# A change to a kernel

A Trainium2 kernel in raw Bass. Each change is traced through the code before it is run; then its result is given, and at the end why.

## The inputs

The reference program's inputs, by name, type and shape:

~~~text
L0_attn_x: float32 [32, 256, 128]
L0_attn_Wq: float32 [128, 128]
L0_attn_bq: float32 [128]
L0_attn_Wk: float32 [128, 128]
L0_attn_bk: float32 [128]
L0_attn_Wv: float32 [128, 128]
L0_attn_bv: float32 [128]
L0_attn_Wo: float32 [128, 128]
L0_attn_bo: float32 [128]
L0_ffn_w_router: float32 [128, 8]
L0_ffn_w1: float32 [8, 128, 256]
L0_ffn_w3: float32 [8, 128, 256]
L0_ffn_w2: float32 [8, 256, 128]
L0_ffn_sw1: float32 [128, 256]
L0_ffn_sw3: float32 [128, 256]
L0_ffn_sw2: float32 [256, 128]
~~~

## The kernel

This version passes the check below. Parts that the changes do not touch are left out, as marked.

~~~python
from contextlib import ExitStack
import concourse.bass as bass
from concourse import mybir
F32 = mybir.dt.float32
F32R = mybir.dt.float32r
BF16 = mybir.dt.bfloat16
U32 = mybir.dt.uint32
ALU = mybir.AluOpType
ACT = mybir.ActivationFunctionType
AX = mybir.AxisListType
P = 128
BANK = 512
NJ = 4
ROWS = P // NJ
EPS = 1e-5
MASKED = -3.0e38
def program(nc, x, wq, bq, wk, bk, wv, bv, wo, bo, w_router, w1, w3, w2, sw1, sw3, sw2, out):
    B, S, D = x.shape
    E, _, HID = w1.shape
    HD = 8
    H = D // HD
    NG = H // NJ
    SEQS = 2
    T = SEQS * S
    NT = T // P
    QT = S // P
    GROUPS = B // SEQS
    NE = E + 1
    NH = HID // P
    STEPS = NE * NH
    PAIRS = NG * SEQS * NJ // 2
    UNITS = SEQS * 3
    SLOTS = 4
    SCALE = float(HD) ** -0.5
    ONE = 3 * HD
    assert D == P and T == BANK and QT == 2 and NH == 2 and GROUPS % 2 == 0 and E == 8
    x_v = x.rearrange("(g s) (t p) d -> g p (s t) d", s=SEQS, p=P)
    out_v = out.rearrange("(g s) (t p) d -> g p (s t) d", s=SEQS, p=P)
    with ExitStack() as ctx:
        def sb(name, shape, dt=F32):
# ... lines 41 to 47 stand in the diff
        wraw = sb("wraw", [P, 4, P])
        wqk = sb("wqk", [P, 2, P])
        wqkhi, wqklo = sb("wqkhi", [P, 2, P], F32R), sb("wqklo", [P, 2, P], F32R)
        wvr = sb("wvr", [P, P + E])
        woT = sb("woT", [P, P])
        bqk = sb("bqk", [P, 2])
        bv_b, bo_b = sb("bv_b", [P, P]), sb("bo_b", [P, P])
        ident, identb = sb("ident", [P, P]), sb("identb", [P, P], BF16)
        causal = sb("causal", [P, 4, P], BF16)
        onerow = sb("onerow", [P, 1])
        iota8 = sb("iota8", [P, E])
        minushalf = sb("minushalf", [P, NT])
        xin = [sb(f"xin{i}", [P, NT, D]) for i in range(2)]
# ... lines 61 to 64 left out
        xT = [sb(f"xT{i}", [P, T]) for i in range(2)]
        xThi = [sb(f"xThi{i}", [P, T], F32R) for i in range(2)]
        xTlo = [sb(f"xTlo{i}", [P, T], F32R) for i in range(2)]
        qkhi = [sb(f"qkhi{i}", [P, T], F32R) for i in range(2)]
        qklo = [sb(f"qklo{i}", [P, T], F32R) for i in range(2)]
        qst = sb("qst", [P, NG, T], F32R)
        qm = sb("qm", [P, NG, T], F32R)
        kbd = sb("kbd", [P, NG, NJ, T], F32R)
        va = [sb(f"va{i}", [P, NT, H, ROWS]) for i in range(2)]
        mx = sb("mx", [P, NG, NT, NJ])
        mcol = sb("mcol", [P, 2, NT, P])
        pt = sb("pt", [P, SLOTS, 2, 3 * P])
        oT = sb("oT", [P, NG, T])
        rec, on = sb("rec", [P, NT, H]), sb("on", [P, NT, D])
# ... lines 79 to 82 left out
        gate1, gate2 = sb("gate1", [P, NT]), sb("gate2", [P, NT])
        hot1, hot2 = sb("hot1", [P, NT, E]), sb("hot2", [P, NT, E])
        cw1, cw2, cw = sb("cw1", [P, NT, E]), sb("cw2", [P, NT, E]), sb("cw", [P, NT, E])
        act1 = [sb(f"act1_{i}", [P, T]) for i in range(2)]
# ... lines 87 to 97 stand in the diff
        waited = sem("waited")
        x_in = [sem(f"x_in{i}") for i in range(2)]
        stored = [sem(f"stored{i}") for i in range(2)]
# ... lines 101 to 107 left out
        xT_copied = sem("xT_copied")
        xT_hi = sem("xT_hi")
        xT_split = sem("xT_split")
        qk_full = sem("qk_full")
        qk_hi = sem("qk_hi")
        qk_split = sem("qk_split")
        qk_stacked = sem("qk_stacked")
# ... lines 115 to 119 left out
        qk_scores = sem("qk_scores")
        max_done = sem("max_done")
# ... lines 122 to 124 left out
        kq_scores = sem("kq_scores")
        exp_done = sem("exp_done")
# ... lines 127 to 129 left out
        oN_full = sem("oN_full")
# ... lines 131 to 134 left out
        h1_full = sem("h1_full")
        h3_full = sem("h3_full")
        silu_done = sem("silu_done")
        hid_done = sem("hid_done")
        y_full = sem("y_full")
        y_added = sem("y_added")
# ... lines 141 to 154 stand in the diff
            return M[USES.index(use) % 2]
        def freed(use, n, group):
            at = USES.index(use)
            before = [k for k in range(at % 2, at, 2) if (group if USES[k] in FINISH else n) is not None]
            if before:
                kind, k = USES[before[-1]]
                base = n if (kind, k) not in FINISH else group
            elif group is None:
                return None
            else:
                kind, k = USES[len(USES) - 2 + at % 2]
                base = group
# ... lines 167 to 169 left out
        def bank_free(pe, use, n, group):
            wait = freed(use, n, group)
            if wait:
                pe.wait_ge(*wait)
# ... lines 174 to 180 left out
        def x_count(n, par):
            return None if n is None else 8 * n + (8 if par else 16)
        block = ctx.enter_context(nc.Block())
        @block.sync
# ... lines 185 to 194 stand in the diff
                    sp.dma_start(bqk[ROWS * j:ROWS * j + ROWS, n:n + 1],
                                 b[ROWS * j:ROWS * j + ROWS].rearrange("(g d) -> d g", d=HD),
# ... lines 197 to 226 stand in the diff
                    sp.dma_start(xin[par][:], x_v[bass.ds(n + 1, 1)].rearrange("o p t d -> (o p) t d"))\
                      .then_inc(x_in[par], 16)
                sp.wait_ge(y_added, 1 + YADDS * (group + 1))
                sp.dma_start(out_v[bass.ds(group, 1)].rearrange("o p t d -> (o p) t d"), res[par][:])\
                  .then_inc(stored[par], 16)
            over_groups(sp, step)
            for s in stored:
# ... lines 234 to 255 stand in the diff
                                        bo_b[:].unsqueeze(1).broadcast_to([P, NT, D]), ALU.add).then_inc(xres_done, 1)
# ... lines 257 to 266 stand in the diff
                diag = pt[:, p % SLOTS, :, 0:2 * P]
                nc.gpsimd.affine_select(out=diag, in_=diag, compare_op=ALU.is_ge, fill=0.0, base=0,
                                        pattern=[[0, 2], [0, 2], [1, P]], channel_multiplier=-1).then_inc(p_masked, 1)
            def step(n, group, par):
# ... lines 271 to 292 stand in the diff
            def hi_of_qk(n):
                for o in range(2):
                    act.wait_ge(qk_full, 2 * n + o + 1)
                    if o == 0 and not (isinstance(n, int) and n == 0):
                        act.wait_ge(qk_stacked, STACKS * n)
                    nc.scalar.activation(qkhi[o][:], bank(("qk", o))[:], ACT.Identity,
# ... lines 299 to 329 stand in the diff
                act.wait_ge(o_full, NG * group + g + 1)
                nc.scalar.activation(oT[:, g, :], Y[g % 2][:], ACT.Copy).then_inc(o_copied, 1)
            over_groups(act, step)
        @block.vector
# ... lines 334 to 361 stand in the diff
                    nc.vector.bn_stats(stats[:, t, :], xin[par][:, t, :]).then_inc(stats_done, 1)
                dve.wait_ge(stats_done, NT * (n + 1))
                dve.sem_inc(waited)
# ... lines 365 to 367 left out
                nc.vector.tensor_scalar(vareps[:], mv[:, :, 1], EPS, None, ALU.add).then_inc(var_done, 1)
            def norm_apply(n, par):
                dve.wait_ge(rstd_done, n + 1)
                for t in range(NT):
                    nc.vector.tensor_scalar(xn[:, t, :], xin[par][:, t, :], mv[:, t, 0:1], rstd[:, t:t + 1],
                                            ALU.subtract, ALU.mult).then_inc(xn_done, 1)
# ... lines 374 to 379 stand in the diff
                                               in1=qkhi[o][:].bitcast(F32), op0=ALU.add, op1=ALU.subtract)\
                  .then_inc(qk_split, 1)
            def copy_v(n, par, k):
                dve.wait_ge(vr_full, 2 * n + k + 1)
                src = bank(("vr", k))[:, 0:2 * (P + E)].rearrange("p (t c) -> p t c", t=2)
                for t in range(2):
                    last = nc.vector.tensor_tensor(va[par][:, 2 * k + t, :, 0:HD],
                                                   src[:, t, 0:P].rearrange("p (h d) -> p h d", d=HD),
                                                   bv_b[:].rearrange("p (h d) -> p h d", d=HD), ALU.add)
                last.then_inc(v_copied, 1)
                nc.vector.tensor_copy(lg[par][:, 2 * k:2 * k + 2, :], src[:, :, P:P + E]).then_inc(lg_copied, 1)
            def route_top(group, par):
                dve.wait_ge(lg_copied, 2 * (group + 1))
                dve.sem_inc(waited)
# ... lines 394 to 402 left out
            def route_gates(group):
# ... lines 404 to 410 left out
                nc.vector.tensor_scalar(gden[:], expgap[:], 1.0, None, ALU.add).then_inc(routed, 1)
# ... lines 412 to 414 left out
                nc.vector.tensor_tensor(cw1[:], hot1[:], gate1[:].unsqueeze(2).broadcast_to([P, NT, E]),
                                        ALU.mult)
                nc.vector.tensor_tensor(gate2[:], expgap[:], gate1[:], ALU.mult).then_inc(routed, 1)
                dve.wait_ge(routed, k + 5)
                nc.vector.tensor_tensor(cw2[:], hot2[:], gate2[:].unsqueeze(2).broadcast_to([P, NT, E]),
# ... lines 420 to 435 stand in the diff
                                        ALU.mult).then_inc(m_split, 1)
                dve.wait_ge(m_split, 2 * (NG * n + g) + 1)
                nc.vector.scalar_tensor_tensor(out=cols[:, :, :, ONE + 1].bitcast(F32R), in0=mx[:, g], scalar=-1.0,
                                               in1=cols[:, :, :, ONE], op0=ALU.mult,
                                               op1=ALU.subtract).then_inc(m_split, 1)
            def add_max(n, g):
# ... lines 442 to 447 stand in the diff
                r = rec[:, t, :].rearrange("p (g j) -> p g j", j=NJ)
                nc.vector.reciprocal(r, src[:, :, :, HD]).then_inc(rec_done, 1)
                dve.wait_ge(rec_done, NT * group + t + 1)
                nc.vector.tensor_tensor(on[:, t, :].rearrange("p (j g d) -> p g j d", g=NG, d=HD), src[:, :, :, 0:HD],
                                        r.unsqueeze(3).broadcast_to([P, NG, NJ, HD]), ALU.mult).then_inc(on_done, 1)
            def hidden(group, s):
                dve.wait_ge(h3_full, STEPS * group + s + 1)
                dve.wait_ge(silu_done, STEPS * group + s + 1)
                nc.vector.tensor_tensor(hid[s // NH % 2][:, s % NH, :], act1[s % 2][:], A[s % 2][:, 1, :],
                                        ALU.mult).then_inc(hid_done, 1)
            def add_expert(group, par, e):
                dve.wait_ge(y_full, NE * group + e + 1)
                if e == 0:
                    dve.wait_ge(xres_done, group + 1)
                if e < E:
                    for t in range(NT):
# ... lines 464 to 466 left out
                        nc.vector.scalar_tensor_tensor(out=acc[:, t, :], in0=Y[e % 2][:, t * D:(t + 1) * D],
                                                       scalar=cw[:, t, e:e + 1], in1=before[:, t, :],
                                                       op0=ALU.mult, op1=ALU.add).then_inc(y_added, 1)
                else:
                    dve.wait_ge(y_added, 1 + YADDS * group + NT * E)
                    dve.wait_ge(stored[par], 16 + 8 * group - (8 if par else 0))
                    nc.vector.tensor_tensor(res[par][:], acc[:], Y[e % 2][:].rearrange("p (t d) -> p t d", d=D),
# ... lines 474 to 524 stand in the diff
            last.then_inc(wT_ready, 1)
            def three(o, hi, lo, xhi, xlo):
                nc.tensor.matmul(o, hi, xhi, start=True, stop=False)
                nc.tensor.matmul(o, hi, xlo, start=False, stop=False)
                return nc.tensor.matmul(o, lo, xhi, start=False, stop=True)
            def transpose_x(n, group):
                bank_free(pe, ("xT", 0), n, group)
                pe.wait_ge(xn_done, NT * (n + 1))
                for t in range(NT):
                    last = nc.tensor.transpose(bank(("xT", 0))[:, t * P:(t + 1) * P], xn[:, t, :], ident[:])
                last.then_inc(xT_full, 1)
            def project_qk(n, group, par):
                pe.wait_ge(xT_split, n + 1)
                for o in range(2):
                    bank_free(pe, ("qk", o), n, group)
# ... lines 540 to 545 stand in the diff
                        last = nc.tensor.matmul(bank(("vr", k))[:, t * (P + E):(t + 1) * (P + E)],
# ... lines 547 to 579 stand in the diff
            def pair_scores(group, p):
                g, b, j0 = of_pair(p)
                if p == 0:
                    pe.wait_ge(hid_done, 1 + STEPS * group)
                if p % 4 == 0:
                    pe.wait_ge(qm_done, NG * group + g + 1)
                if p >= 2:
                    pe.wait_ge(exp_done, PAIRS * group + p - 1)
                for a in range(2):
                    o = A[p % 2][:, a, 0:3 * P].rearrange("p (c q) -> p c q", q=P)
                    for kt, columns in ((1, o[:, 0:2]), (0, o[:, 0:3:2])):
                        last = nc.tensor.matmul(columns, kbd[:, g, j0 + a, b * S + kt * P:b * S + (kt + 1) * P],
                                                qm[:, g, b * S:(b + 1) * S].rearrange("p (c q) -> p c q", q=P),
                                                start=True, stop=True)
                last.then_inc(kq_scores, 1)
            def pair_output(group, par, p):
# ... lines 596 to 599 left out
                if p % 4 == 0 and g >= 2:
                    pe.wait_ge(o_copied, NG * group + g - 1)
                pe.wait_ge(p_masked, PAIRS * group + p + 1)
                for a in range(2):
                    j = j0 + a
                    o = Y[g % 2][ROWS * j:ROWS * (j + 1), b * S:(b + 1) * S]
                    h = NG * j + g
                    pr = pt[:, p % SLOTS, a, :].rearrange("p (c q) -> p c q", q=P)
                    nc.tensor.matmul(o.rearrange("p (c q) -> p c q", q=P), va[par][:, QT * b, h, :], pr[:, 0:3:2],
                                     start=True, stop=False)
                    last = nc.tensor.matmul(o[:, P:2 * P], va[par][:, QT * b + 1, h, :], pr[:, 1],
# ... lines 611 to 628 stand in the diff
                else:
                    pe.wait_ge(y_added, 1 + YADDS * group + NT * (e - 1))
                pe.wait_ge(hid_done, 1 + STEPS * group + NH * (e + 1))
                if e == NE - 1:
                    pe.wait_ge(onT_copied, group + 1)
                for t in range(NT):
                    o, c = Y[e % 2][:, t * D:(t + 1) * D], slice(t * P, (t + 1) * P)
                    for hh in range(NH):
                        last = nc.tensor.matmul(o, hid[e % 2][:, hh, c], w2s[:, e, hh, :], start=(hh == 0),
                                                stop=(hh == NH - 1 and e < NE - 1))
# ... lines 639 to 652 stand in the diff
                for t in range(NT):
                    last = nc.tensor.transpose(bank(("onT", 0))[:, t * P:(t + 1) * P], on[:, t, :], ident[:])
                last.then_inc(onT_full, 1)
# ... lines 656 to 701 stand in the diff
        "L0_attn_bo", "L0_ffn_w_router", "L0_ffn_w1", "L0_ffn_w3", "L0_ffn_w2", "L0_ffn_sw1", "L0_ffn_sw3",
        "L0_ffn_sw2"]
def kernel(**inputs):
# ... lines 705 to 718 left out
~~~

## The check

Each version is built for the chip and then run in the instruction-level simulator with its race detector on. The run must end, and the outputs must be finite and agree with the reference within bounds. A version can fail by a data race, a semaphore race, a deadlock, NaN or inf, wrong values, a read of memory that it has not written, or a refusal by the build. The simulator fills memory that was never written with NaN and refuses most reads of bytes that still belong to an earlier tile. The race detector takes semaphore waits and drains, with what follows from them, as order. Queue order serves between TensorE's matmuls and transposes, except in the row-tile case below; on another engine it does not order a compute instruction's write after an earlier compute instruction's read, whatever the distance. It also counts as data races, when nothing orders them, two engines on one PSUM bank and 32-partition quadrant, reads included; two matmuls from different row tiles of one tiling mode into one bank and quadrant; and two Pool instructions in which different Q7 cores both read or both write the same 16 partitions, the cores being counted from each operand's start partition. A wait on an engine's compute instruction covers its earlier compute instructions. Most reads of SBUF or PSUM bytes last written under another tensor's name are refused, padding included.

## Change 1, to the kernel above

~~~diff
--- before.py
+++ after.py
@@ -41,7 +41,6 @@
             return ctx.enter_context(nc.sbuf_tensor(name, shape, dt))
         def sem(name):
             return ctx.enter_context(nc.semaphore(name))
-        w13 = sb("w13", [P, NE, HID])
         w1hi, w1lo = sb("w1hi", [P, NE, HID], F32R), sb("w1lo", [P, NE, HID], F32R)
         w3hi, w3lo = sb("w3hi", [P, NE, HID], F32R), sb("w3lo", [P, NE, HID], F32R)
         w2s = sb("w2s", [P, NE, NH, D])
@@ -87,11 +86,14 @@
         hid = [sb(f"hid{i}", [P, NH, T]) for i in range(2)]
         acc = sb("acc", [P, NT, D])
         res = [sb(f"res{i}", [P, NT, D]) for i in range(2)]
+        w1raw = pt[:].rearrange("p s a c -> p (s a c)")[:, 0:NE * HID].rearrange("p (e h) -> p e h", h=HID)
+        w3raw = w2s[:].rearrange("p e a d -> p e (a d)")
         A = [ctx.enter_context(nc.psum_tensor(f"A{i}", [P, 2, BANK], F32)) for i in range(2)]
         Y = [ctx.enter_context(nc.psum_tensor(f"Y{i}", [P, BANK], F32)) for i in range(2)]
         M = [ctx.enter_context(nc.psum_tensor(f"M{i}", [P, BANK], F32)) for i in range(2)]
         d_watt, d_wexp, d_w2, d_bias = sem("d_watt"), sem("d_wexp"), sem("d_w2"), sem("d_bias")
-        c_pool, c_dve, c_ones = sem("c_pool"), sem("c_dve"), sem("c_ones")
+        c_ident, c_small, c_kzero = sem("c_ident"), sem("c_small"), sem("c_kzero")
+        c_va, c_zero, c_onerow, c_ones = sem("c_va"), sem("c_zero"), sem("c_onerow"), sem("c_ones")
         wT_ready, wT_copied = sem("wT_ready"), sem("wT_copied")
         wqk_hi, wqk_split = sem("wqk_hi"), sem("wqk_split")
         wexp_hi, wexp_split = sem("wexp_hi"), sem("wexp_split")
@@ -141,14 +143,18 @@
         STACKS = 16 * 2 * NJ * 3
         ROUTE = 2 * NT + 9
         YADDS = E * NT + 1
-        FIRST = 3
-        USES = [("xT", 0), ("qk", 0), ("qk", 1), ("vr", 0), ("vr", 1)]
+        PER_SLOT = 2
+        X_AT, V_AT, QK_AT = 2, 4, 7
+        FIRST = 4
+        SLOTS_G = UNITS // PER_SLOT
+        USES = [("xT", 0), ("vr", 0), ("vr", 1), ("qk", 0), ("qk", 1)]
         USES += [("oN", t) for t in range(NT)] + [("onT", 0)]
         FINISH = set(USES[5:])
-        for g in range(NG + 1):
+        for slot in range(NG * SLOTS_G + 1):
+            g, k = divmod(slot, SLOTS_G)
             if g < NG:
-                USES += [("scores", UNITS * g + k) for k in range(UNITS)]
-            if g > 0:
+                USES += [("scores", PER_SLOT * slot + u) for u in range(PER_SLOT)]
+            if g > 0 and k == 0:
                 USES += [("mT", g - 1)]
         assert len(USES) % 2 == 0
         def bank(use):
@@ -185,10 +191,9 @@
         def _(sp):
             for s in stored:
                 sp.sem_inc(s, 16)
+            sp.dma_start(xin[0][:], x_v[0]).then_inc(x_in[0], 16)
             for n, w in enumerate((wq, wk, wv, wo)):
                 sp.dma_start(wraw[:, n, :], w).then_inc(d_watt, 16)
-            sp.dma_start(xin[0][:], x_v[0]).then_inc(x_in[0], 16)
-            sp.dma_start(xin[1][:], x_v[1]).then_inc(x_in[1], 16)
             sp.dma_start(wvr[:, P:P + E], w_router).then_inc(d_watt, 16)
             for n, b in enumerate((bq, bk)):
                 for j in range(NJ):
@@ -197,30 +202,37 @@
                                  allow_slow_non_contiguous=True).then_inc(d_bias, 16)
             for b, t in ((bv, bv_b), (bo, bo_b)):
                 sp.dma_start(t[:], b.partition_broadcast(P)).then_inc(d_bias, 16)
-            sp.dma_start(w13[:, 0:E, :], w1.rearrange("e d h -> d e h")).then_inc(d_wexp, 16)
-            sp.dma_start(w13[:, E, :], sw1).then_inc(d_wexp, 16)
-            for e in range(E):
-                sp.dma_start(w2s[:, e], w2[e].rearrange("(a p) d -> p a d", p=P)).then_inc(d_w2, 16)
-            sp.dma_start(w2s[:, E], sw2.rearrange("(a p) d -> p a d", p=P)).then_inc(d_w2, 16)
-            def stack(n):
-                for o, (dst, parts) in enumerate(((qst, (qkhi, qkhi, qklo)), (kbd, (qkhi, qklo, qkhi)))):
-                    sp.wait_ge(qk_split, 2 * n + o + 1)
-                    for j in range(NJ):
-                        for r in range(3):
-                            at = ROWS * j + HD * r
-                            to = dst[at:at + HD] if o == 0 else dst[at:at + HD, :, j, :]
-                            sp.dma_start(to.bitcast(F32), parts[r][o][ROWS * j:ROWS * j + ROWS, :].bitcast(F32)).then_inc(qk_stacked, 16)
+            for raw, w, sw in ((w1raw, w1, sw1), (w3raw, w3, sw3)):
+                sp.dma_start(raw[:, 0:E, :], w.rearrange("e d h -> d e h")).then_inc(d_wexp, 16)
+                sp.dma_start(raw[:, E, :], sw).then_inc(d_wexp, 16)
+            sp.dma_start(xin[1][:], x_v[1]).then_inc(x_in[1], 16)
+            def stack(n, o, dst, parts):
+                sp.wait_ge(qk_split, 2 * n + o + 1)
+                for j in range(NJ):
+                    for r in range(3):
+                        at = ROWS * j + HD * r
+                        to = dst[at:at + HD] if o == 0 else dst[at:at + HD, :, j, :]
+                        sp.dma_start(to.bitcast(F32), parts[r][o][ROWS * j:ROWS * j + ROWS, :].bitcast(F32))\
+                          .then_inc(qk_stacked, 16)
+            def stack_q(n):
+                stack(n, 0, qst, (qkhi, qkhi, qklo))
+            def stack_k(n):
+                stack(n, 1, kbd, (qkhi, qklo, qkhi))
             def step(n, group, par):
                 if group is None:
+                    sp.wait_ge(c_zero, 1)
+                    stack_q(n)
                     sp.wait_ge(c_ones, NJ)
-                    stack(n)
-                    sp.wait_ge(wexp_split, 1)
-                    sp.dma_start(w13[:, 0:E, :], w3.rearrange("e d h -> d e h")).then_inc(d_wexp, 16)
-                    sp.dma_start(w13[:, E, :], sw3).then_inc(d_wexp, 16)
+                    stack_k(n)
+                    sp.wait_ge(wexp_split, 2)
+                    for e in range(E):
+                        sp.dma_start(w2s[:, e], w2[e].rearrange("(a p) d -> p a d", p=P)).then_inc(d_w2, 16)
+                    sp.dma_start(w2s[:, E], sw2.rearrange("(a p) d -> p a d", p=P)).then_inc(d_w2, 16)
                     return
                 if n is not None:
+                    stack_q(n)
                     sp.wait_ge(kq_scores, PAIRS * (group + 1))
-                    stack(n)
+                    stack_k(n)
                 if n is not None and not (isinstance(n, int) and n == GROUPS - 1):
                     sp.wait_ge(xn_done, NT * (group + 1))
                     sp.wait_ge(xres_done, group + 1)
@@ -234,22 +246,20 @@
                 sp.wait_ge(s, 16 + 16 * GROUPS // 2)
         @block.gpsimd
         def _(pool):
-            nc.gpsimd.memset(ident[:], 0.0).then_inc(c_pool, 1)
-            nc.gpsimd.memset(identb[:], 0.0).then_inc(c_pool, 1)
-            nc.gpsimd.memset(causal[:], 0.0).then_inc(c_pool, 1)
-            pool.wait_ge(c_pool, 3)
-            for m in (ident, identb):
-                nc.gpsimd.affine_select(out=m[:], in_=m[:], compare_op=ALU.not_equal, fill=1.0, base=0,
-                                        pattern=[[-1, P]], channel_multiplier=1).then_inc(c_pool, 1)
+            nc.gpsimd.memset(ident[:], 0.0).then_inc(c_ident, 1)
+            nc.gpsimd.memset(identb[:], 0.0).then_inc(c_small, 1)
+            nc.gpsimd.memset(causal[:], 0.0).then_inc(c_small, 1)
+            pool.wait_ge(c_ident, 1)
+            nc.gpsimd.affine_select(out=ident[:], in_=ident[:], compare_op=ALU.not_equal, fill=1.0, base=0,
+                                    pattern=[[-1, P]], channel_multiplier=1).then_inc(c_ident, 1)
+            nc.gpsimd.memset(minushalf[:], -0.5).then_inc(c_small, 1)
+            pool.wait_ge(c_small, 3)
+            nc.gpsimd.affine_select(out=identb[:], in_=identb[:], compare_op=ALU.not_equal, fill=1.0, base=0,
+                                    pattern=[[-1, P]], channel_multiplier=1).then_inc(c_small, 1)
             nc.gpsimd.affine_select(out=causal[:], in_=causal[:], compare_op=ALU.is_ge, fill=MASKED, base=0,
-                                    pattern=[[0, 4], [-1, P]], channel_multiplier=1).then_inc(c_pool, 1)
+                                    pattern=[[0, 4], [-1, P]], channel_multiplier=1).then_inc(c_small, 1)
             nc.gpsimd.iota(iota8[:], pattern=[[1, E]], base=0, channel_multiplier=0,
-                           allow_small_or_imprecise_dtypes=True).then_inc(c_pool, 1)
-            nc.gpsimd.memset(minushalf[:], -0.5).then_inc(c_pool, 1)
-            nc.gpsimd.memset(qst[:].bitcast(F32), 0.0).then_inc(c_pool, 1)
-            nc.gpsimd.memset(kbd[:].bitcast(F32), 0.0).then_inc(c_pool, 1)
-            nc.gpsimd.memset(mcol[:], 0.0).then_inc(c_pool, 1)
-            pool.wait_ge(d_bias, 16 * (2 * NJ + 2))
+                           allow_small_or_imprecise_dtypes=True).then_inc(c_small, 1)
             def xres_of(n, par, count):
                 pool.wait_ge(x_in[par], count)
                 nc.gpsimd.tensor_tensor(xres[par][:], xin[par][:],
@@ -257,10 +267,6 @@
             def inverse_deviation(n):
                 pool.wait_ge(var_done, n + 1)
                 nc.gpsimd.tensor_tensor(rstd[:], vareps[:], minushalf[:], ALU.pow).then_inc(rstd_done, 1)
-            def split_x(n, par):
-                pool.wait_ge(xT_hi, n + 1)
-                nc.gpsimd.tensor_tensor(xTlo[par][:], xT[par][:], xThi[par][:].bitcast(F32),
-                                        ALU.subtract).then_inc(xT_split, 1)
             def mask(group, p):
                 pool.wait_ge(exp_done, PAIRS * group + p + 1)
                 pool.sem_inc(waited)
@@ -271,22 +277,19 @@
                 count = x_count(n, 1 - par)
                 if group is None:
                     inverse_deviation(n)
+                    nc.gpsimd.memset(kbd[:].bitcast(F32), 0.0).then_inc(c_kzero, 1)
+                    pool.wait_ge(d_bias, 16 * (2 * NJ + 2))
                     xres_of(n, 1 - par, count)
-                    split_x(n, 1 - par)
                     return
                 for p in range(PAIRS):
                     if p == 0 and n is not None:
                         inverse_deviation(n)
                     mask(group, p)
-                    if p == 5 and n is not None:
-                        xres_of(n, 1 - par, count)
-                    if p == 6 and n is not None:
-                        split_x(n, 1 - par)
+                if n is not None:
+                    xres_of(n, 1 - par, count)
             over_groups(pool, step)
         @block.scalar
         def _(act):
-            act.wait_ge(wT_copied, 2)
-            nc.scalar.activation(wqkhi[:], wqk[:], ACT.Copy).then_inc(wqk_hi, 1)
             def split_x(n, par):
                 act.wait_ge(xT_copied, n + 1)
                 nc.scalar.activation(xThi[par][:], bank(("xT", 0))[:], ACT.Copy).then_inc(xT_hi, 1)
@@ -299,31 +302,34 @@
                                          bias=bqk[:, o:o + 1]).then_inc(qk_hi, 1)
             def step(n, group, par):
                 if group is None:
+                    act.wait_ge(wT_copied, 2)
+                    nc.scalar.activation(wqkhi[:], wqk[:], ACT.Copy).then_inc(wqk_hi, 1)
+                    split_x(n, 1 - par)
                     act.wait_ge(d_bias, 16 * (2 * NJ + 2))
-                    split_x(n, 1 - par)
                     hi_of_qk(n)
-                    for k, hi in enumerate((w1hi, w3hi)):
+                    for k, (hi, raw) in enumerate(((w1hi, w1raw), (w3hi, w3raw))):
                         act.wait_ge(d_wexp, 32 * (k + 1))
-                        nc.scalar.activation(hi[:], w13[:], ACT.Copy).then_inc(wexp_hi, 1)
+                        nc.scalar.activation(hi[:], raw, ACT.Copy).then_inc(wexp_hi, 1)
                     return
                 for p in range(PAIRS):
                     act.wait_ge(kq_scores, PAIRS * group + p + 1)
                     nc.scalar.activation(pt[:, p % SLOTS], A[p % 2][:, :, 0:3 * P], ACT.Exp, scale=SCALE)\
                       .then_inc(exp_done, 1)
-                    if p == 2:
+                    if p == 1:
                         act.wait_ge(routed, ROUTE * group + 2 * NT + 2)
                         nc.scalar.activation(expgap[:], gap[:], ACT.Exp).then_inc(gap_exp, 1)
-                    if p == 5 and n is not None:
+                    if p == X_AT and n is not None:
                         split_x(n, 1 - par)
-                    if p == 9 and n is not None:
+                    if p == QK_AT + 1 and n is not None:
                         hi_of_qk(n)
                     if p % 4 == 2 and p > 4:
                         copy_o(act, group, p // 4 - 1)
-                copy_o(act, group, NG - 1)
                 for s in range(STEPS):
                     act.wait_ge(h1_full, STEPS * group + s + 1)
                     nc.scalar.activation(act1[s % 2][:], A[s % 2][:, 0, :], ACT.Silu).then_inc(silu_done, 1)
-                    if s == 3:
+                    if s == 0:
+                        copy_o(act, group, NG - 1)
+                    if s == 2:
                         act.wait_ge(onT_full, group + 1)
                         nc.scalar.activation(onT[:], bank(("onT", 0))[:], ACT.Copy).then_inc(onT_copied, 1)
             def copy_o(act, group, g):
@@ -334,28 +340,32 @@
         def _(dve):
             dve.sem_inc(hid_done)
             dve.sem_inc(y_added)
-            for i in range(2):
-                nc.vector.memset(va[i][:], 0.0).then_inc(c_dve, 1)
-            dve.wait_ge(c_dve, 2)
-            for i in range(2):
-                nc.vector.memset(va[i][:, :, :, HD:HD + 1], 1.0).then_inc(c_dve, 1)
-            dve.wait_ge(c_pool, 11)
-            nc.vector.tensor_reduce(onerow[:], ident[:].rearrange("p (j r) -> p j r", r=ROWS)[:, :, ONE:ONE + 2],
-                                    AX.XY, ALU.add).then_inc(c_dve, 1)
-            dve.wait_ge(wT_ready, 1)
-            for o in range(2):
-                nc.vector.tensor_copy(wqk[:, o, :].rearrange("p (j d g) -> p j g d", j=NJ, d=HD),
-                                      A[0][:, 0, o * P:(o + 1) * P].rearrange("p (j g d) -> p j g d", j=NJ, d=HD))\
-                  .then_inc(wT_copied, 1)
-            nc.vector.tensor_copy(wvr[:, 0:P], A[0][:, 0, 2 * P:3 * P]).then_inc(wT_copied, 1)
-            nc.vector.tensor_copy(woT[:], A[0][:, 0, 3 * P:4 * P]).then_inc(wT_copied, 1)
-            dve.wait_ge(wqk_hi, 1)
-            nc.vector.tensor_tensor(wqklo[:], wqk[:], wqkhi[:].bitcast(F32), ALU.subtract).then_inc(wqk_split, 1)
-            dve.wait_ge(c_dve, 5)
-            for j in range(NJ):
-                rows = slice(ROWS * j, ROWS * (j + 1))
-                nc.vector.tensor_scalar(kbd[rows, :, j, :], kbd[rows, :, j, :].bitcast(F32), onerow[rows, 0:1], None,
-                                        ALU.add).then_inc(c_ones, 1)
+            def attention_weights():
+                dve.wait_ge(wT_ready, 1)
+                for o in range(2):
+                    nc.vector.tensor_copy(wqk[:, o, :].rearrange("p (j d g) -> p j g d", j=NJ, d=HD),
+                                          A[0][:, 0, o * P:(o + 1) * P].rearrange("p (j g d) -> p j g d", j=NJ, d=HD))\
+                      .then_inc(wT_copied, 1)
+                nc.vector.tensor_copy(wvr[:, 0:P], A[0][:, 0, 2 * P:3 * P]).then_inc(wT_copied, 1)
+                nc.vector.tensor_copy(woT[:], A[0][:, 0, 3 * P:4 * P]).then_inc(wT_copied, 1)
+                dve.wait_ge(wqk_hi, 1)
+                nc.vector.tensor_tensor(wqklo[:], wqk[:], wqkhi[:].bitcast(F32), ALU.subtract).then_inc(wqk_split, 1)
+            def value_padding():
+                for i in range(2):
+                    nc.vector.memset(va[i][:], 0.0).then_inc(c_va, 1)
+                dve.wait_ge(c_va, 2)
+                for i in range(2):
+                    nc.vector.memset(va[i][:, :, :, HD:HD + 1], 1.0).then_inc(c_va, 1)
+            def ones_of_k():
+                dve.wait_ge(c_ident, 2)
+                nc.vector.tensor_reduce(onerow[:], ident[:].rearrange("p (j r) -> p j r", r=ROWS)[:, :, ONE:ONE + 2],
+                                        AX.XY, ALU.add).then_inc(c_onerow, 1)
+                dve.wait_ge(c_onerow, 1)
+                dve.wait_ge(c_kzero, 1)
+                for j in range(NJ):
+                    rows = slice(ROWS * j, ROWS * (j + 1))
+                    nc.vector.tensor_scalar(kbd[rows, :, j, :], kbd[rows, :, j, :].bitcast(F32), onerow[rows, 0:1],
+                                            None, ALU.add).then_inc(c_ones, 1)
             def norm_stats(n, par, count):
                 dve.wait_ge(x_in[par], count)
                 for t in range(NT):
@@ -374,6 +384,10 @@
             def copy_x(n, par):
                 dve.wait_ge(xT_full, n + 1)
                 nc.vector.tensor_copy(xT[par][:], bank(("xT", 0))[:]).then_inc(xT_copied, 1)
+            def lo_of_x(n, par):
+                dve.wait_ge(xT_hi, n + 1)
+                nc.vector.tensor_tensor(xTlo[par][:], xT[par][:], xThi[par][:].bitcast(F32),
+                                        ALU.subtract).then_inc(xT_split, 1)
             def lo_of_qk(n, o):
                 dve.wait_ge(qk_hi, 2 * n + o + 1)
                 nc.vector.scalar_tensor_tensor(out=qklo[o][:], in0=bank(("qk", o))[:], scalar=bqk[:, o:o + 1],
@@ -420,16 +434,17 @@
                                         ALU.mult).then_inc(routed, 1)
                 dve.wait_ge(routed, k + 6)
                 nc.vector.tensor_tensor(cw[:], cw1[:], cw2[:], ALU.add).then_inc(routed, 1)
-            def maxima(n, g):
-                for k in range(UNITS):
-                    b, u = divmod(k, 3)
-                    src = bank(("scores", UNITS * g + k))
-                    dve.wait_ge(qk_scores, UNITS * (NG * n + g) + k + 1)
-                    if u == 0:
-                        o, i = mx[:, g, QT * b, :], src[:].rearrange("p (j k) -> p j k", j=NJ)
-                    else:
-                        o, i = mx[:, g, QT * b + 1, 2 * u - 2:2 * u], src[:].rearrange("p (j k) -> p j k", j=2)
-                    nc.vector.reduce_max(o, i, AX.X).then_inc(max_done, 1)
+            def row_maxima(n, k):
+                b, u = divmod(k % UNITS, 3)
+                g = k // UNITS
+                src = bank(("scores", k))
+                dve.wait_ge(qk_scores, UNITS * NG * n + k + 1)
+                if u == 0:
+                    o, i = mx[:, g, QT * b, :], src[:].rearrange("p (j k) -> p j k", j=NJ)
+                else:
+                    o, i = mx[:, g, QT * b + 1, 2 * u - 2:2 * u], src[:].rearrange("p (j k) -> p j k", j=2)
+                nc.vector.reduce_max(o, i, AX.X).then_inc(max_done, 1)
+            def split_max(n, g):
                 cols = mcol[:, g % 2].rearrange("p t (j r) -> p t j r", r=ROWS)
                 dve.wait_ge(max_done, UNITS * (NG * n + g + 1))
                 nc.vector.tensor_scalar(cols[:, :, :, ONE].bitcast(F32R), mx[:, g], -1.0, None,
@@ -442,6 +457,15 @@
                 dve.wait_ge(mT_full, NG * n + g + 1)
                 nc.vector.tensor_tensor(qm[:, g, :], qst[:, g, :].bitcast(F32), bank(("mT", g))[:],
                                         ALU.add).then_inc(qm_done, 1)
+            def maxima(n, slot):
+                g, k = divmod(slot, SLOTS_G)
+                if g < NG:
+                    for u in range(PER_SLOT):
+                        row_maxima(n, PER_SLOT * slot + u)
+                    if k == SLOTS_G - 1:
+                        split_max(n, g)
+                if g > 0 and k == 0:
+                    add_max(n, g - 1)
             def normalise(group, t):
                 src = bank(("oN", t))[:].rearrange("p (g j r) -> p g j r", g=NG, r=ROWS)
                 dve.wait_ge(oN_full, NT * group + t + 1)
@@ -474,51 +498,54 @@
                                             ALU.add).then_inc(y_added, 1)
             def step(n, group, par):
                 count = x_count(n, 1 - par)
+                if group is None:
+                    value_padding()
                 if n is not None:
                     norm_stats(n, 1 - par, count)
-                if group is not None:
+                if group is None:
+                    for z in (qst[:].bitcast(F32), mcol[:]):
+                        nc.vector.memset(z, 0.0).then_inc(c_zero, 1)
+                else:
                     route_top(group, par)
                 if n is not None:
                     norm_apply(n, 1 - par)
-                if group is not None:
+                if group is None:
+                    attention_weights()
+                else:
                     route_gates(group)
                 if n is not None:
+                    copy_x(n, 1 - par)
+                    lo_of_x(n, 1 - par)
                     if group is None:
                         dve.wait_ge(d_bias, 16 * (2 * NJ + 2))
-                    copy_x(n, 1 - par)
+                    copy_v(n, 1 - par, 0)
+                    copy_v(n, 1 - par, 1)
                     lo_of_qk(n, 0)
                     lo_of_qk(n, 1)
-                    copy_v(n, 1 - par, 0)
-                    copy_v(n, 1 - par, 1)
                 if group is None:
-                    for g in range(NG):
-                        maxima(n, g)
-                        if g > 0:
-                            add_max(n, g - 1)
-                    add_max(n, NG - 1)
-                    for k, (hi, lo) in enumerate(((w1hi, w1lo), (w3hi, w3lo))):
+                    ones_of_k()
+                    for k, (lo, raw, hi) in enumerate(((w1lo, w1raw, w1hi), (w3lo, w3raw, w3hi))):
                         dve.wait_ge(wexp_hi, k + 1)
-                        nc.vector.tensor_tensor(lo[:], w13[:], hi[:].bitcast(F32), ALU.subtract).then_inc(wexp_split, 1)
+                        nc.vector.tensor_tensor(lo[:], raw, hi[:].bitcast(F32), ALU.subtract).then_inc(wexp_split, 1)
+                    for slot in range(NG * SLOTS_G + 1):
+                        maxima(n, slot)
                     return
                 for e in range(NE):
-                    hidden(group, NH * e)
-                    hidden(group, NH * e + 1)
+                    for hh in range(NH):
+                        s = NH * e + hh
+                        hidden(group, s)
+                        if e == 0:
+                            for t in range(hh * NT // NH, (hh + 1) * NT // NH):
+                                normalise(group, t)
+                        if n is not None and 0 <= s - FIRST <= NG * SLOTS_G:
+                            maxima(n, s - FIRST)
                     if e > 0:
                         add_expert(group, par, e - 1)
-                    if e == 0:
-                        for t in range(NT):
-                            normalise(group, t)
-                    if n is not None and FIRST <= e <= FIRST + NG:
-                        g = e - FIRST
-                        if g < NG:
-                            maxima(n, g)
-                        if g > 0:
-                            add_max(n, g - 1)
                 add_expert(group, par, NE - 1)
             over_groups(dve, step)
         @block.tensor
         def _(pe):
-            pe.wait_ge(c_pool, 11)
+            pe.wait_ge(c_ident, 2)
             pe.wait_ge(d_watt, 16 * 5)
             for k in range(4):
                 last = nc.tensor.transpose(A[0][:, 0, k * P:(k + 1) * P], wraw[:, k, :], ident[:])
@@ -540,6 +567,7 @@
                     three(bank(("qk", o))[:], wqkhi[:, o, :], wqklo[:, o, :], xThi[par][:], xTlo[par][:])\
                         .then_inc(qk_full, 1)
             def project_v(n, group, par):
+                pe.wait_ge(xT_copied, n + 1)
                 for k in range(2):
                     bank_free(pe, ("vr", k), n, group)
                     for t in range(2):
@@ -547,33 +575,39 @@
                                                 xT[par][:, (2 * k + t) * P:(2 * k + t + 1) * P], wvr[:],
                                                 start=True, stop=True)
                     last.then_inc(vr_full, 1)
-            def scores(n, group, g):
-                if g == 0:
+            def scores(n, group, k):
+                g = k // UNITS
+                b, u = divmod(k % UNITS, 3)
+                if k == 0:
                     pe.wait_ge(qk_stacked, STACKS * (n + 1))
-                for k in range(UNITS):
-                    b, u = divmod(k, 3)
-                    use = ("scores", UNITS * g + k)
-                    o = bank(use)
-                    bank_free(pe, use, n, group)
-                    at = b * S + (P if u else 0)
-                    q = qst[:, g, at:at + P]
-                    if u == 0:
-                        nc.tensor.matmul(o[:].rearrange("p (j k) -> p j k", j=NJ), q, kbd[:, g, :, at:at + P],
-                                         start=True, stop=False)
-                        last = nc.tensor.matmul(o[:].rearrange("p (j k) -> p j k", j=NJ), identb[:], causal[:],
-                                                start=False, stop=True)
-                    else:
-                        nc.tensor.matmul(o[:].rearrange("p (j k) -> p j k", j=2), q,
-                                         kbd[:, g, 2 * u - 2:2 * u, b * S:(b + 1) * S], start=True, stop=False)
-                        last = nc.tensor.matmul(o[:].rearrange("p (j k) -> p j k", j=2)[:, :, P:2 * P], identb[:],
-                                                causal[:, 0:2, :], start=False, stop=True)
-                    last.then_inc(qk_scores, 1)
+                o = bank(("scores", k))
+                bank_free(pe, ("scores", k), n, group)
+                at = b * S + (P if u else 0)
+                q = qst[:, g, at:at + P]
+                if u == 0:
+                    nc.tensor.matmul(o[:].rearrange("p (j k) -> p j k", j=NJ), q, kbd[:, g, :, at:at + P],
+                                     start=True, stop=False)
+                    last = nc.tensor.matmul(o[:].rearrange("p (j k) -> p j k", j=NJ), identb[:], causal[:],
+                                            start=False, stop=True)
+                else:
+                    nc.tensor.matmul(o[:].rearrange("p (j k) -> p j k", j=2), q,
+                                     kbd[:, g, 2 * u - 2:2 * u, b * S:(b + 1) * S], start=True, stop=False)
+                    last = nc.tensor.matmul(o[:].rearrange("p (j k) -> p j k", j=2)[:, :, P:2 * P], identb[:],
+                                            causal[:, 0:2, :], start=False, stop=True)
+                last.then_inc(qk_scores, 1)
             def transpose_max(n, group, g):
                 bank_free(pe, ("mT", g), n, group)
                 pe.wait_ge(m_split, 2 * (NG * n + g + 1))
                 for t in range(NT):
                     last = nc.tensor.transpose(bank(("mT", g))[:, t * P:(t + 1) * P], mcol[:, g % 2, t, :], ident[:])
                 last.then_inc(mT_full, 1)
+            def prepare_maxima(n, group, slot):
+                g, k = divmod(slot, SLOTS_G)
+                if g < NG:
+                    for u in range(PER_SLOT):
+                        scores(n, group, PER_SLOT * slot + u)
+                if g > 0 and k == 0:
+                    transpose_max(n, group, g - 1)
             def of_pair(p):
                 g, r = divmod(p, SEQS * 2)
                 return g, r // 2, (r % 2) * 2
@@ -611,18 +645,17 @@
                                             start=False, stop=True)
                 if p % 4 == 3:
                     last.then_inc(o_full, 1)
-            def up(group, par, e):
-                for hh in range(NH):
-                    s = NH * e + hh
-                    if s < 2:
-                        pe.wait_ge(exp_done, PAIRS * (group + 1) - 1 + s)
-                    else:
-                        pe.wait_ge(hid_done, STEPS * group + s)
-                    c = slice(hh * P, (hh + 1) * P)
-                    three(A[s % 2][:, 0, :], w1hi[:, e, c], w1lo[:, e, c], xThi[par][:], xTlo[par][:])\
-                        .then_inc(h1_full, 1)
-                    three(A[s % 2][:, 1, :], w3hi[:, e, c], w3lo[:, e, c], xThi[par][:], xTlo[par][:])\
-                        .then_inc(h3_full, 1)
+            def up(group, par, s):
+                e, hh = divmod(s, NH)
+                if s < 2:
+                    pe.wait_ge(exp_done, PAIRS * (group + 1) - 1 + s)
+                else:
+                    pe.wait_ge(hid_done, STEPS * group + s)
+                c = slice(hh * P, (hh + 1) * P)
+                three(A[s % 2][:, 0, :], w1hi[:, e, c], w1lo[:, e, c], xThi[par][:], xTlo[par][:])\
+                    .then_inc(h1_full, 1)
+                three(A[s % 2][:, 1, :], w3hi[:, e, c], w3lo[:, e, c], xThi[par][:], xTlo[par][:])\
+                    .then_inc(h3_full, 1)
             def down(group, e):
                 if e < 2:
                     pe.wait_ge(o_copied, NG * (group + 1) - 1 + e)
@@ -639,14 +672,14 @@
                     if e == NE - 1:
                         last = nc.tensor.matmul(o, onT[:, c], woT[:], start=False, stop=True)
                 last.then_inc(y_full, 1)
-            def attention_rows(n, group):
-                for t in range(NT):
-                    bank_free(pe, ("oN", t), n, group)
+            def attention_rows(n, group, t):
+                bank_free(pe, ("oN", t), n, group)
+                if t == 0:
                     pe.wait_ge(o_copied, NG * (group + 1))
-                    for g in range(NG):
-                        last = nc.tensor.transpose(bank(("oN", t))[:, g * P:(g + 1) * P], oT[:, g, t * P:(t + 1) * P],
-                                                   ident[:])
-                    last.then_inc(oN_full, 1)
+                for g in range(NG):
+                    last = nc.tensor.transpose(bank(("oN", t))[:, g * P:(g + 1) * P], oT[:, g, t * P:(t + 1) * P],
+                                               ident[:])
+                last.then_inc(oN_full, 1)
             def attention_columns(n, group):
                 bank_free(pe, ("onT", 0), n, group)
                 pe.wait_ge(on_done, NT * (group + 1))
@@ -656,46 +689,48 @@
             def step(n, group, par):
                 if group is None:
                     transpose_x(n, group)
+                    pe.wait_ge(wT_copied, 4)
+                    project_v(n, group, 1 - par)
                     pe.wait_ge(wqk_split, 1)
                     project_qk(n, group, 1 - par)
-                    pe.wait_ge(wT_copied, 4)
-                    project_v(n, group, 1 - par)
-                    for g in range(NG):
-                        scores(n, group, g)
-                        if g > 0:
-                            transpose_max(n, group, g - 1)
-                    transpose_max(n, group, NG - 1)
+                    pe.wait_ge(c_small, 6)
+                    for slot in range(NG * SLOTS_G + 1):
+                        if slot == SLOTS_G:
+                            pe.wait_ge(c_zero, 2)
+                        prepare_maxima(n, group, slot)
                     pe.wait_ge(wexp_split, 2)
                     pe.wait_ge(d_w2, 16 * NE)
-                    pe.wait_ge(c_dve, 4)
+                    pe.wait_ge(c_va, 4)
                     return
                 lag = 3
                 for p in range(PAIRS + lag):
                     if p < PAIRS:
                         pair_scores(group, p)
                     if n is not None:
-                        if p == 4:
+                        if p == X_AT:
                             transpose_x(n, group)
-                        if p == 8:
+                        if p == V_AT:
+                            project_v(n, group, 1 - par)
+                        if p == QK_AT:
                             project_qk(n, group, 1 - par)
-                        if p == 10:
-                            project_v(n, group, 1 - par)
+                    if p == PAIRS + lag - 2:
+                        up(group, par, 0)
                     if p >= lag:
                         pair_output(group, par, p - lag)
                 for e in range(NE):
-                    up(group, par, e)
+                    for hh in range(NH):
+                        s = NH * e + hh
+                        if s > 0:
+                            up(group, par, s)
+                        if e == 0:
+                            for t in range(hh * NT // NH, (hh + 1) * NT // NH):
+                                attention_rows(n, group, t)
+                        if s == 2:
+                            attention_columns(n, group)
+                        if n is not None and 0 <= s - FIRST <= NG * SLOTS_G:
+                            prepare_maxima(n, group, s - FIRST)
                     if e > 0:
                         down(group, e - 1)
-                    if e == 0:
-                        attention_rows(n, group)
-                    if e == 1:
-                        attention_columns(n, group)
-                    if n is not None and FIRST <= e <= FIRST + NG:
-                        g = e - FIRST
-                        if g < NG:
-                            scores(n, group, g)
-                        if g > 0:
-                            transpose_max(n, group, g - 1)
                 down(group, NE - 1)
             over_groups(pe, step)
 _INS = ["L0_attn_x", "L0_attn_Wq", "L0_attn_bq", "L0_attn_Wk", "L0_attn_bk", "L0_attn_Wv", "L0_attn_bv", "L0_attn_Wo",
~~~

### Trace

1. The diff, in order.
 - `w13` goes. `w1raw` becomes a view of `pt` and `w3raw` a view of `w2s`.
 - `c_pool` and `c_dve` split into `c_ident`, `c_small`, `c_kzero`, `c_va`, `c_zero`, `c_onerow`.
 - `USES` is reordered (vr before qk) and scores go in slots of two; this touches the M banks.
 - SP loads x first, then issues w1, sw1, w3 and sw3 on `d_wexp` back to back. `stack` splits into q and k, and w2 is loaded after `wexp_split` 2.
 - Pool: constants reordered, `split_x` removed, `xres_of` moved to the end.
 - ACT: `wqkhi` moves into `step`, splits read the raw views, and the positions of `split_x`, `hi_of_qk` and `copy_o` change.
 - DVE: zeroes `qst` and `mcol`, gains `lo_of_x`, works on maxima by slot.
 - PE: `up` per step, `prepare_maxima` per slot, `attention_rows` split over two steps.

2. Views. `pt` holds 4*2*384 = 3072 floats per partition, and `w1raw` takes 9*256 = 2304. `w2s` holds 9*2*128 = 2304, exactly `w3raw`. Both are views of one tensor each, so no bytes are read under another name. SBUF use falls by 9 KiB with `w13` gone.

3. Does a later writer overtake the raw readers? The w2 DMAs wait `wexp_split` 2. DVE raises that after reading `raw` and after waiting `wexp_hi`, so ACT's read is done too. The first Exp into `pt` waits `kq_scores`, which PE raises only after its prologue wait `wexp_split` 2. The end of the raw views' lives is ordered.

4. Does the first reader of the raw views get landed data? SP runs, with no wait between, `for raw, w, sw in ((w1raw, w1, sw1), (w3raw, w3, sw3))`, two DMAs each with `.then_inc(d_wexp, 16)`. The increments total 64 from four DMAs. ACT runs `act.wait_ge(d_wexp, 32 * (k + 1))`: 32 for k = 0, 64 for k = 1. For k = 1 the total is complete and unambiguous. For k = 0, 32 can be made of w1 and sw1, of sw1 and sw3, of w3 and sw3, or of partial increments from several.

5. Does the common SP queue put w1's increments first? The Trainium skill's DMA page says completion is not FIFO per issuing engine, and that with two DMAs in flight on one semaphore a wait meant for the earlier can pass on the later one's engine completions. The two sw loads are small beside the [128, 8, 256] loads, so mixed counts are plausible. Nothing before ACT's k = 0 wait orders w3's issue after it: ACT first waits `wT_copied`, `xT_copied`, `d_bias`, `qk_full`, none tied to w1's landing. In the old text the w3 loads stood behind `sp.wait_ge(wexp_split, 1)`, so only 32 increments could exist at the first wait. That line went with `w13`. The wait at 32 can be met by different increments, and ACT's read of `w1raw` is unordered with the w1 DMA.

6. Other shared DMA counts: `d_watt` is waited at 80, its total of five; `d_bias` at 16*(8+2) = 160, its total; `d_w2` at 144, its total. `x_in` is one semaphore per buffer. These close. For `qk_stacked`, PE waits `STACKS * (n + 1)`, with both halves of n in. `stack_q(n)` starts only after `qk_split` 2n+1, which follows ACT's wait for `STACKS * n`, so counts of two n do not mix.

7. Constant semaphores. Pool raises `c_small` three times (identb, causal, minushalf), waits 3, then three more make 6, which PE waits for. `c_ident` goes 1, then 2. `c_va` goes 2, then 4. `c_zero` 1 comes from `qst`, and DVE's queue is strict FIFO, so stage 1 of this count is `qst`. `kbd` is zeroed by Pool before `c_kzero`, and `ones_of_k` waits it; SP's `stack_k` waits `c_ones` 4. `mcol` is zeroed before DVE's `norm_apply`; PE's transposes follow `xn_done` and DVE then waits `xT_full`, so the memset precedes `split_max`.

8. Banks. NG = 4 and SLOTS_G = 3, giving 5 + 5 + 24 + 4 = 38 uses, which is even. `FINISH = set(USES[5:])` is taken before the scores are added, so it is oN and onT. The order xT, vr0, vr1, qk0, qk1 matches PE's calls; oN 0 to 3 come at s = 0 and 1, onT at s = 2, scores from s = 4. At slot 3 the order is scores 6, 7, then mT 0, as in `prepare_maxima`. The body of the freeing table (167 to 169) is left out; its keys are by kind.

9. Hang? At s = 7 PE runs `up` 7, scores 6 and 7, then `transpose_max` 0, which needs `m_split` 2 from DVE at s = 6 and the maximum of score 6, which DVE takes after `hidden` 7; that needs only `up` 7, already issued. The last slot is 12 at s = 16, below 18. `up` 0 at p = 17 waits `exp_done` 15, covering pair 14 in A[0]. ACT's `copy_o` of group 3 follows Silu 0, whose `up` precedes the last two `pair_output` calls, and these need no later ACT work. At p = 7 `project_qk` precedes `hi_of_qk` at p = 8. No cycle appears.

10. New DVE `lo_of_x` waits `xT_hi`; the old PE readers of `xTlo` are covered because `xT_full` follows them on PE's queue. `stack_q` overwrites `qst` before the `kq_scores` wait, but `qk_split` comes after DVE's earlier `add_max`, which itself followed PE's scores. Both close.

11. Weighing: the one open fault is `d_wexp` at 32 with 64 increments in flight. It exists on every schedule as an ambiguous wait, while the stale or unwritten read of `w1raw` behind it depends on timing. The forecast is a semaphore race on `d_wexp`, with a data race on `pt` as the next reading.

Verdict before the run: it fails with a semaphore race (chance of passing: 7 in 100).

### Result

The version failed with a semaphore race.

~~~text
SemaphoreRace: Activation (I-600) waits for semaphore $101 d_wexp >= 32, which can be met by SP (I-70) (incremented it to 16), SP (I-71) (incremented it to 32) and also by SP (I-72) (incremented it to 48), SP (I-73) (incremented it to 64): on hardware the wait may pass after either.
~~~

## Trying a fix

Steps 4 and 5 found this fault. Activation's first weight wait, `d_wexp` >= 32, should count SP's I-70 and I-71 (w1, sw1), but I-72 and I-73 (w3, sw3) raise the same semaphore to 64 unordered. Each matrix needs its own count; that keeps all four loads back to back.

~~~diff
--- before.py
+++ after.py
@@ -92,5 +92,6 @@
         Y = [ctx.enter_context(nc.psum_tensor(f"Y{i}", [P, BANK], F32)) for i in range(2)]
         M = [ctx.enter_context(nc.psum_tensor(f"M{i}", [P, BANK], F32)) for i in range(2)]
-        d_watt, d_wexp, d_w2, d_bias = sem("d_watt"), sem("d_wexp"), sem("d_w2"), sem("d_bias")
+        d_watt, d_w2, d_bias = sem("d_watt"), sem("d_w2"), sem("d_bias")
+        d_wexp = [sem(f"d_wexp{i}") for i in range(2)]
         c_ident, c_small, c_kzero = sem("c_ident"), sem("c_small"), sem("c_kzero")
         c_va, c_zero, c_onerow, c_ones = sem("c_va"), sem("c_zero"), sem("c_onerow"), sem("c_ones")
@@ -203,7 +204,7 @@
             for b, t in ((bv, bv_b), (bo, bo_b)):
                 sp.dma_start(t[:], b.partition_broadcast(P)).then_inc(d_bias, 16)
-            for raw, w, sw in ((w1raw, w1, sw1), (w3raw, w3, sw3)):
-                sp.dma_start(raw[:, 0:E, :], w.rearrange("e d h -> d e h")).then_inc(d_wexp, 16)
-                sp.dma_start(raw[:, E, :], sw).then_inc(d_wexp, 16)
+            for landed, raw, w, sw in ((d_wexp[0], w1raw, w1, sw1), (d_wexp[1], w3raw, w3, sw3)):
+                sp.dma_start(raw[:, 0:E, :], w.rearrange("e d h -> d e h")).then_inc(landed, 16)
+                sp.dma_start(raw[:, E, :], sw).then_inc(landed, 16)
             sp.dma_start(xin[1][:], x_v[1]).then_inc(x_in[1], 16)
             def stack(n, o, dst, parts):
@@ -309,5 +310,5 @@
                     hi_of_qk(n)
                     for k, (hi, raw) in enumerate(((w1hi, w1raw), (w3hi, w3raw))):
-                        act.wait_ge(d_wexp, 32 * (k + 1))
+                        act.wait_ge(d_wexp[k], 32)
                         nc.scalar.activation(hi[:], raw, ACT.Copy).then_inc(wexp_hi, 1)
                     return
~~~

Each of the two semaphores receives exactly two increments of 16, and Activation waits for the full 32 of the one that belongs to the view it reads, so no other DMA can meet the wait. One more semaphore is allocated, likely within the 256 on the core, of which some are reserved. The remaining risk is a fault that the first hid: the left-out freeing table must cover Activation's read of bank `xT` before `vr` 1 reuses it under the new order. Chance of passing: 80 in 100.

The patched version passed the check.

The run confirms that the wait is no longer ambiguous and that no second fault shows; the patched version was not run on a chip. The patch cures the fault, adds no order between the four loads and keeps them back to back. No other printed DMA wait needs mending. The forecast's worry over bank `xT` and `vr` 1 rested on the left-out freeing table; the pass reports no race there.

## Why change 1 failed

The deciding rule is the message's own and also that of the Trainium skill's DMA page: completion is not FIFO per issuing engine, and a count on a semaphore shared by DMAs in flight can pass early, seen on trn2 as stale data. In the passing kernel `sp.wait_ge(wexp_split, 1)` held the w3 loads until the w1 copy had been read. A chip could be harmed: ACT could copy `w1raw` before it has landed (not run).

The trace in hindsight. The forecast was right, and steps 4 and 5 decided it. Step 6 holds too: the other shared DMA counts needed no change. Step 8 rested partly on left-out lines of the freeing code. The data race on `pt` named in step 11 was not reported in the first run; its message names only the semaphore race. It would be a consequence of the same fault, and the patched version passed without it.

To carry over. When a change lets DMA loads that used to be separated by a wait be issued back to back, add up every increment that can be in flight on their shared semaphore. A wait for less than that total does not say which transfers have landed, unless each increment that it leaves out is ordered after the wait or after the increments that it counts.
